# Moving the four-tap causal convolution from folded TensorE matmuls to VectorE multiply-adds, with its buffers, semaphores and start-up constants

A Trainium2 kernel in raw Bass, reviewed for correctness before it was run.

## The reference

~~~python
import numpy as np
import jax
import jax.numpy as jnp
def _softmax(x, axis=-1):
    return jax.nn.softmax(x, axis=axis)
def _gelu(x):
    return jax.nn.gelu(x, approximate=True)
def _silu(x):
    return jax.nn.silu(x)
def _sigmoid(x):
    return jax.nn.sigmoid(x)
def _layernorm(x, axis=-1, eps=1e-05):
    m = jnp.mean(x, axis=axis, keepdims=True)
    v = jnp.var(x, axis=axis, keepdims=True)
    return (x - m) / jnp.sqrt(v + eps)
def _scatter_add(tgt, idx, src, axis=0):
    return tgt.at[idx].add(src)
def _segment_sum(src, seg, n):
    return jax.ops.segment_sum(src, seg, n)
kernel_name = 'mk_recurrent_d1_jaxref_r4_f74a61'
def setup_inputs(seed: int=0):
    np.random.seed(seed)
    _w = jnp.asarray
    def _L0_attn_setup():
        import jax, jax.numpy as jnp
        import numpy as np
        B_, L_, D_ = (8, 512, 256)
        BD_ = 128
        DIN_ = 256
        NST_ = 16
        KC_ = 4
        DTR_ = 32
        def _silu(v):
            return v * jax.nn.sigmoid(v)
        def _forward(x, W_down, b_down, W_in, conv_w, conv_b, W_x, W_dt, b_dt, A_log, D_skip, W_out, ln_g, ln_b, W_up, b_up):
            h = x @ W_down + b_down
            xz = h @ W_in
            xc, z = jnp.split(xz, 2, axis=-1)
            L = xc.shape[1]
            xp = jnp.pad(xc, ((0, 0), (KC_ - 1, 0), (0, 0)))
            conv = conv_b + sum((xp[:, k:k + L, :] * conv_w[:, k] for k in range(KC_)))
            xc = _silu(conv)
            x_dbl = xc @ W_x
            dt_in = x_dbl[..., :DTR_]
            Bm = x_dbl[..., DTR_:DTR_ + NST_]
            Cm = x_dbl[..., DTR_ + NST_:]
            dt = jax.nn.softplus(dt_in @ W_dt + b_dt)
            A = -jnp.exp(A_log)
            def step(hprev, inp):
                dt_t, B_t, C_t, x_t = inp
                dA = jnp.exp(dt_t[:, :, None] * A)
                hnew = hprev * dA + (dt_t * x_t)[:, :, None] * B_t[:, None, :]
                y = jnp.einsum('bdn,bn->bd', hnew, C_t)
                return (hnew, y)
            h0 = jnp.zeros((xc.shape[0], DIN_, NST_), xc.dtype)
            seq = (dt.transpose(1, 0, 2), Bm.transpose(1, 0, 2), Cm.transpose(1, 0, 2), xc.transpose(1, 0, 2))
            _, ys = jax.lax.scan(step, h0, seq)
            y = ys.transpose(1, 0, 2) + D_skip * xc
            y = y * _silu(z)
            m = y @ W_out
            mu = m.mean(-1, keepdims=True)
            var = m.var(-1, keepdims=True)
            m = (m - mu) * jax.lax.rsqrt(var + 1e-05) * ln_g + ln_b
            return m @ W_up + b_up
        key = jax.random.key(seed)
        ks = jax.random.split(key, 10)
        s = 0.02
        x = jax.random.normal(ks[0], (B_, L_, D_), jnp.float32)
        W_down = jax.random.normal(ks[1], (D_, BD_), jnp.float32) * s
        b_down = jnp.zeros((BD_,), jnp.float32)
        W_in = jax.random.normal(ks[2], (BD_, 2 * DIN_), jnp.float32) * s
        conv_w = jax.random.normal(ks[3], (DIN_, KC_), jnp.float32) * 0.1
        conv_b = jnp.zeros((DIN_,), jnp.float32)
        W_x = jax.random.normal(ks[4], (DIN_, DTR_ + 2 * NST_), jnp.float32) * s
        W_dt = jax.random.normal(ks[5], (DTR_, DIN_), jnp.float32) * 0.1
        b_dt = jnp.full((DIN_,), -4.6, jnp.float32)
        A_log = jnp.log(jnp.broadcast_to(jnp.arange(1, NST_ + 1, dtype=jnp.float32), (DIN_, NST_)))
        D_skip = jnp.ones((DIN_,), jnp.float32)
        W_out = jax.random.normal(ks[6], (DIN_, BD_), jnp.float32) * s
        ln_g = jnp.ones((BD_,), jnp.float32)
        ln_b = jnp.zeros((BD_,), jnp.float32)
        W_up = jax.random.normal(ks[7], (BD_, D_), jnp.float32) * s
        b_up = jnp.zeros((D_,), jnp.float32)
        return dict(x=x, W_down=W_down, b_down=b_down, W_in=W_in, conv_w=conv_w, conv_b=conv_b, W_x=W_x, W_dt=W_dt, b_dt=b_dt, A_log=A_log, D_skip=D_skip, W_out=W_out, ln_g=ln_g, ln_b=ln_b, W_up=W_up, b_up=b_up)
    _L0_attn_in = _L0_attn_setup()
    def _L0_ffn_setup():
        import jax, jax.numpy as jnp
        import numpy as np
        B, T, D, H, E = (4, 512, 256, 512, 8)
        TOP_K = int(E * 0.25)
        key = jax.random.key(seed)
        ks = jax.random.split(key, 6)
        x = jax.random.normal(ks[0], (B, T, D), dtype=jnp.float32)
        gate = jax.random.normal(ks[1], (D, E), dtype=jnp.float32)
        W1 = jax.random.normal(ks[2], (E, D, H), dtype=jnp.float32) * D ** (-0.5)
        b1 = jnp.zeros((E, H), dtype=jnp.float32)
        W2 = jax.random.normal(ks[3], (E, H, D), dtype=jnp.float32) * H ** (-0.5)
        b2 = jnp.zeros((E, D), dtype=jnp.float32)
        return {'x': x, 'gate': gate, 'W1': W1, 'b1': b1, 'W2': W2, 'b2': b2}
    _L0_ffn_in = _L0_ffn_setup()
    _d = {'L0_attn_x': _L0_attn_in['x'], 'L0_attn_W_down': _L0_attn_in['W_down'], 'L0_attn_b_down': _L0_attn_in['b_down'], 'L0_attn_W_in': _L0_attn_in['W_in'], 'L0_attn_conv_w': _L0_attn_in['conv_w'], 'L0_attn_conv_b': _L0_attn_in['conv_b'], 'L0_attn_W_x': _L0_attn_in['W_x'], 'L0_attn_W_dt': _L0_attn_in['W_dt'], 'L0_attn_b_dt': _L0_attn_in['b_dt'], 'L0_attn_A_log': _L0_attn_in['A_log'], 'L0_attn_D_skip': _L0_attn_in['D_skip'], 'L0_attn_W_out': _L0_attn_in['W_out'], 'L0_attn_ln_g': _L0_attn_in['ln_g'], 'L0_attn_ln_b': _L0_attn_in['ln_b'], 'L0_attn_W_up': _L0_attn_in['W_up'], 'L0_attn_b_up': _L0_attn_in['b_up'], 'L0_ffn_gate': _L0_ffn_in['gate'], 'L0_ffn_W1': _L0_ffn_in['W1'], 'L0_ffn_b1': _L0_ffn_in['b1'], 'L0_ffn_W2': _L0_ffn_in['W2'], 'L0_ffn_b2': _L0_ffn_in['b2']}
    _x0 = _d['L0_attn_x']
    _d['L0_attn_x'] = jax.random.normal(jax.random.fold_in(jax.random.key(seed), 1), (16, 512, 256), dtype=_x0.dtype)
    del _x0
    return _d
def reference(L0_attn_x, L0_attn_W_down, L0_attn_b_down, L0_attn_W_in, L0_attn_conv_w, L0_attn_conv_b, L0_attn_W_x, L0_attn_W_dt, L0_attn_b_dt, L0_attn_A_log, L0_attn_D_skip, L0_attn_W_out, L0_attn_ln_g, L0_attn_ln_b, L0_attn_W_up, L0_attn_b_up, L0_ffn_gate, L0_ffn_W1, L0_ffn_b1, L0_ffn_W2, L0_ffn_b2):
    def _L0_attn_ref(x, W_down, b_down, W_in, conv_w, conv_b, W_x, W_dt, b_dt, A_log, D_skip, W_out, ln_g, ln_b, W_up, b_up):
        import jax, jax.numpy as jnp
        import numpy as np
        B_, L_, D_ = (8, 512, 256)
        BD_ = 128
        DIN_ = 256
        NST_ = 16
        KC_ = 4
        DTR_ = 32
        def _silu(v):
            return v * jax.nn.sigmoid(v)
        def _forward(x, W_down, b_down, W_in, conv_w, conv_b, W_x, W_dt, b_dt, A_log, D_skip, W_out, ln_g, ln_b, W_up, b_up):
            h = x @ W_down + b_down
            xz = h @ W_in
            xc, z = jnp.split(xz, 2, axis=-1)
            L = xc.shape[1]
            xp = jnp.pad(xc, ((0, 0), (KC_ - 1, 0), (0, 0)))
            conv = conv_b + sum((xp[:, k:k + L, :] * conv_w[:, k] for k in range(KC_)))
            xc = _silu(conv)
            x_dbl = xc @ W_x
            dt_in = x_dbl[..., :DTR_]
            Bm = x_dbl[..., DTR_:DTR_ + NST_]
            Cm = x_dbl[..., DTR_ + NST_:]
            dt = jax.nn.softplus(dt_in @ W_dt + b_dt)
            A = -jnp.exp(A_log)
            def step(hprev, inp):
                dt_t, B_t, C_t, x_t = inp
                dA = jnp.exp(dt_t[:, :, None] * A)
                hnew = hprev * dA + (dt_t * x_t)[:, :, None] * B_t[:, None, :]
                y = jnp.einsum('bdn,bn->bd', hnew, C_t)
                return (hnew, y)
            h0 = jnp.zeros((xc.shape[0], DIN_, NST_), xc.dtype)
            seq = (dt.transpose(1, 0, 2), Bm.transpose(1, 0, 2), Cm.transpose(1, 0, 2), xc.transpose(1, 0, 2))
            _, ys = jax.lax.scan(step, h0, seq)
            y = ys.transpose(1, 0, 2) + D_skip * xc
            y = y * _silu(z)
            m = y @ W_out
            mu = m.mean(-1, keepdims=True)
            var = m.var(-1, keepdims=True)
            m = (m - mu) * jax.lax.rsqrt(var + 1e-05) * ln_g + ln_b
            return m @ W_up + b_up
        return _forward(x, W_down, b_down, W_in, conv_w, conv_b, W_x, W_dt, b_dt, A_log, D_skip, W_out, ln_g, ln_b, W_up, b_up)
    def _L0_ffn_ref(x, gate, W1, b1, W2, b2):
        import jax, jax.numpy as jnp
        import numpy as np
        B, T, D, H, E = (4, 512, 256, 512, 8)
        TOP_K = int(E * 0.25)
        raw_gate = jax.nn.softmax(jnp.einsum('btd,de->bte', x, gate), axis=-1)
        topk_scores, topk_idx = jax.lax.top_k(raw_gate, TOP_K)
        mask = jax.nn.one_hot(topk_idx, E, dtype=raw_gate.dtype).sum(axis=-2)
        gate_topk = mask * raw_gate
        gate_topk = gate_topk / jnp.maximum(gate_topk.sum(axis=-1, keepdims=True), 1e-12)
        h = jax.nn.relu(jnp.einsum('btd,edh->beth', x, W1) + b1[None, :, None, :])
        expert_out = jnp.einsum('beth,ehd->betd', h, W2) + b2[None, :, None, :]
        out = jnp.einsum('bte,betd->btd', gate_topk, expert_out)
        return out
    x = L0_attn_x
    xn = _layernorm(x, axis=-1)
    s = _L0_attn_ref(xn, L0_attn_W_down, L0_attn_b_down, L0_attn_W_in, L0_attn_conv_w, L0_attn_conv_b, L0_attn_W_x, L0_attn_W_dt, L0_attn_b_dt, L0_attn_A_log, L0_attn_D_skip, L0_attn_W_out, L0_attn_ln_g, L0_attn_ln_b, L0_attn_W_up, L0_attn_b_up)
    g = _silu(_L0_ffn_ref(xn, L0_ffn_gate, L0_ffn_W1, L0_ffn_b1, L0_ffn_W2, L0_ffn_b2))
    x = x + s * g
    return x
_drawn_inputs = setup_inputs
def setup_inputs(seed=0):
    import zlib
    import numpy as np
    out = dict(_drawn_inputs(seed))
    spreads = {'L0_attn_b_down': (0.0, 0.8),
     'L0_attn_conv_b': (0.0, 0.42),
     'L0_attn_b_dt': (-4.599999904632568, 0.6),
     'L0_attn_D_skip': (1.0, 0.6),
     'L0_attn_ln_g': (1.0, 0.6),
     'L0_attn_ln_b': (0.0, 0.8),
     'L0_attn_b_up': (0.0, 0.1),
     'L0_ffn_b1': (0.0, 0.8),
     'L0_ffn_b2': (0.0, 0.8)}
    factors = {'L0_attn_W_down': 3.095,
     'L0_attn_W_in': 2.96,
     'L0_attn_conv_w': 8.0,
     'L0_attn_W_x': 8.0,
     'L0_attn_W_dt': 8.0,
     'L0_attn_A_log': 8.0,
     'L0_attn_W_out': 2.963}
    for name, (base, spread) in spreads.items():
        noise = np.random.default_rng([zlib.crc32(name.encode()), seed]).standard_normal(out[name].shape)
        drawn = base * np.exp(spread * noise) if base else spread * noise
        out[name] = jnp.asarray(drawn.astype(out[name].dtype))
    for name, factor in factors.items():
        out[name] = (out[name] * factor).astype(out[name].dtype)
    return out
~~~

## The kernel before

This version passed the check below.

Parts that the change does not touch are left out, as marked.

~~~python
from contextlib import ExitStack
import concourse.bass as bass
from concourse import mybir
ALU = mybir.AluOpType
ACT = mybir.ActivationFunctionType
AX = mybir.AxisListType
F32 = mybir.dt.float32
BF16 = mybir.dt.bfloat16
I32 = mybir.dt.int32
U32 = mybir.dt.uint32
P = 128
NSEQ, L, D = 16, 512, 256
TT = L // P
KD = D // P
BD = 128
DIN = 256
NH = DIN // P
NST = 16
TAPS = 4
DTR = 32
E, HID = 8, 512
KH = HID // P
TOP_K = 2
EPS = 1e-5
PAIRS = NST // 2
TOKENS = NSEQ * L
UNIT = 8
NU = TOKENS // (UNIT * P)
RING = 4
ROW = D + 2
SLOTS = 512
ST = SLOTS // P
REGION = TOKENS + SLOTS
NO_TOKEN = float(1 << 20)
TILE_PAIRS = 6
TILES = 3 * (2 * TILE_PAIRS + 1)
assert TILES >= (TOP_K * TOKENS + E * (SLOTS - 1)) // SLOTS
NT = TILES + 1
FRONT = ["V0", "V1", "Z0", "Z1", "X", "D0", "D1"]
BACK = ["M", "MT", "S0", "S1"]
JOB_AT = {(5, 0): "V0", (5, 1): "V1", (6, 0): "Z0", (6, 1): "Z1", (7, 0): "M", (8, 0): "X", (9, 0): "D0",
          (9, 1): "MT", (10, 0): "D1", (10, 1): "S0", (11, 0): "S1"}
STATES = 8
LAST_SUM = 4
# ... lines 45 to 58 left out
PAIR_LAG = {4: 4}, {4: 6}
FOUR_LAG = {4: 6}
SUM_LAG = {4: 8, 1: 5}
TILE_JOBS = ["h0", "h1", "h2", "h3", "T0", "T1", "o0", "o1"]
# ... lines 63 to 65 left out
MIXED = 4
MIX_AT = {}
# ... lines 68 to 71 left out
LAST_STEP = 2 * NST
# ... lines 73 to 79 left out
def build(nc, x, W_down, b_down, W_in, conv_w, conv_b, W_x, W_dt, b_dt, A_log, D_skip, W_out, ln_g, ln_b,
          W_up, b_up, gate, W1, b1, W2, b2, out, slots_dram, f_dram, s_dram):
    with ExitStack() as ctx:
        def sb(name, shape, dt=F32):
            return ctx.enter_context(nc.sbuf_tensor(name, shape, dt))
        def ps(name):
            return ctx.enter_context(nc.psum_tensor(name, [P, 512], F32))
        def sem(name):
            return ctx.enter_context(nc.semaphore(name))
        w_down = sb("w_down", [P, KD, BD])
        w_in = sb("w_in", [P, 2 * DIN])
        w_conv = sb("w_conv", [P, TAPS, DIN])
        w_x = sb("w_x", [P, NH, 2 * NST + DTR])
        w_dt = sb("w_dt", [64, DIN])
        w_out = sb("w_out", [P, NH, BD])
        w_up = sb("w_up", [P, D])
        w_up_g = sb("w_up_g", [P, D])
        w_gate = sb("w_gate", [P, KD, E])
        b1_c = sb("b1_c", [P, E, KH])
        b_down_c = sb("b_down_c", [P, 1])
        conv_w_c = sb("conv_w_c", [P, NH, TAPS])
        conv_b_c = sb("conv_b_c", [P, NH])
        b_dt_c = sb("b_dt_c", [P, NH])
        a_log_c = sb("a_log_c", [P, NH, NST])
# ... lines 104 to 107 left out
        ln_b_c = sb("ln_b_c", [P, 1])
        ln_b_wide = sb("ln_b_wide", [P, P])
        up_const = sb("up_const", [P, D])
        ident = sb("ident", [P, P])
        before = sb("before", [P, P])
        ones = sb("ones", [P, P])
        select = sb("select", [96, 2 * NST, P], BF16)
        lower = sb("lower", [P, E, E])
        eps_c = sb("eps_c", [P, 1])
        h_all = sb("h_all", [P, NSEQ, TAPS - 1 + L])
        gate_lo = sb("gate_lo", [P, TOKENS // P])
        gate_hi = sb("gate_hi", [P, TOKENS // P])
        tile_expert = sb("tile_expert", [P, NT])
        tile_table = sb("tile_table", [P, 2, NT], I32)
        list_end = sb("list_end", [P, E], I32)
        state = sb("state", [P, STATES, NH, L])
        c_wide = sb("c_wide", [P, 2, L])
        shared = sb("shared", [P, 11792])
        def part(*shape, of=shared):
            nonlocal taken
            size = 1
            for k in shape:
                size *= k
            flat = of[:, taken:taken + size]
            taken += size
            names = "abcd"[:len(shape)]
            if len(shape) == 1:
                return flat
            return flat.rearrange(f"p ({' '.join(names)}) -> p {' '.join(names)}",
                                  **{k: v for k, v in list(zip(names, shape))[1:]})
        taken = 0
        rows = [part(UNIT, ROW) for _ in range(RING)]
        pad_rows = part(ST, ROW)
        tap_diag = part(TAPS, NH, P)
        early = state[:, :, :, :].rearrange("p n h t -> p (n h t)")
        taken = 0
        xnT = [part(KD, UNIT * P, of=early) for _ in range(2)]
        above = part(UNIT, E, E, of=early)
        equal = part(UNIT, E, E, of=early)
        taken = 0
        w1 = [part(KD, HID) for _ in range(2)]
        w2 = [part(KH, D) for _ in range(2)]
        slot_rows = [part(ST, ROW) for _ in range(2)]
        slotT = part(KD, SLOTS)
        hT = part(KH, SLOTS)
        y_rows = [part(ST, D) for _ in range(2)]
        b2_wide = [part(D) for _ in range(2)]
        taken = 0
        f_rows = [part(TT, 2 * D) for _ in range(MIXED)]
        s_rows = [part(TT, D) for _ in range(MIXED - 1)]
        early = h_all[:, :, :].rearrange("p s t -> p (s t)")
        taken = 0
        s_rows.append(part(TT, D, of=early))
        x_rows = [part(TT, D, of=early) for _ in range(MIXED)]
        assert taken <= (NSEQ - 1) * (TAPS - 1 + L)
        ln_stats = sb("ln_stats", [P, UNIT, 6])
        ln_mv = sb("ln_mv", [P, UNIT, 2])
        ln_log = sb("ln_log", [P, UNIT])
        ln_rstd = sb("ln_rstd", [P, UNIT])
        logits = sb("logits", [P, UNIT, E])
        lexp = sb("lexp", [P, UNIT, E])
        prob = sb("prob", [P, UNIT, E])
        rank = sb("rank", [P, UNIT, E])
        mask = sb("mask", [P, 2, UNIT, E])
# ... lines 172 to 231 left out
        x_loaded0 = sem("x_loaded0")
        x_loaded1 = sem("x_loaded1")
        x_loaded2 = sem("x_loaded2")
        x_loaded3 = sem("x_loaded3")
        dve_consts = sem("dve_consts")
        pool_memset = sem("pool_memset")
        consts_ready = sem("consts_ready")
        iotas_ready = sem("iotas_ready")
        iotas_float = sem("iotas_float")
        taps_diag = sem("taps_diag")
        taps_wide = sem("taps_wide")
        w_made = sem("w_made")
        lnb_wide = sem("lnb_wide")
        lnb_up = sem("lnb_up")
        a_exp_ready = sem("a_exp_ready")
        a_ready = sem("a_ready")
        r_stats = sem("r_stats")
        r_rstd = sem("r_rstd")
        r_xn = sem("r_xn")
        r_turned = sem("r_turned")
# ... lines 252 to 346 left out
        m_stored = [m_stored0, m_stored1, m_stored2, m_stored3]
        def front_count(f, job):
            return f * len(FRONT) + FRONT.index(job) + 1
        def back_count(b, job):
# ... lines 351 to 353 left out
        def tile_of(k, q, t):
            return 6 * k + 3 * q + t, (q + t) % 2, 3 * k + (3 * q + t) // 2
        def later(s, n, back=4):
            return n >= back or not isinstance(s, int) or s > 0
        x_units = x.rearrange("s l d -> (s l) d").rearrange("(u c p) d -> u p c d", p=P, c=UNIT)
# ... lines 359 to 388 left out
        def _(sp):
# ... lines 390 to 469 left out
            for buf in range(2):
                sp.wait_ge(y_scattered[buf], 16 * ST * ((TILES + 1 - buf) // 2 + 1))
            sp.wait_ge(front_filled, front_count(NSEQ - 2, "Z1"))
            for d in range(MIXED):
                load_mix(d)
# ... lines 475 to 489 left out
        def _(pe):
# ... lines 491 to 515 left out
            def place_unit(u, j):
# ... lines 517 to 519 left out
                mm(pM[:, UNIT * E:2 * UNIT * E], ones[:, :], picks.rearrange("p c e -> p e c"),
                   start=True, stop=True).then_inc(r_place, 1)
            def spread(s, q, n):
                g = s * NST + n
# ... lines 524 to 526 left out
                if later(s, n, 2):
                    pe.wait_ge(drive_ready, g - 1)
                mm(pB[n % 2][:, :], select[:, n, :], bc[:, q, :], start=True, stop=True).then_inc(b_wide_ready, 1)
                if later(s, n, 1):
                    pe.wait_ge(c_copied, g)
                mm(pC[:, :], select[:, NST + n, :], bc[:, q, :], start=True, stop=True).then_inc(c_wide_ready, 1)
            def add_up(s, group):
                size = together(s)
# ... lines 535 to 538 left out
                if group == 0 and later(s, 0):
                    pe.wait_ge(y_read, s)
                for half in range(NH):
                    last = mm(pY[half][:, :], ident[:, :], state[:, (group * size + size - 1) % STATES, half, :],
                              start=(group == 0), stop=(group == NST // size - 1), skip_group_check=True)
                last.then_inc(summed, 1)
            def front_job(f, q, job, back_done):
                if job != FRONT[0] or later(f, 0):
                    pe.wait_ge(front_drained, front_count(f, job) - 1)
                if back_done is not None:
                    pe.wait_ge(back_drained, back_done)
                i = int(job[1]) if len(job) > 1 else 0
                if job[0] == "V":
                    for t in range(TAPS):
                        last = mm(pM[:, :], w_conv[:, t, i * P:(i + 1) * P], h_all[:, f, t:t + L],
                                  start=(t == 0), stop=(t == TAPS - 1))
                elif job[0] == "Z":
                    last = mm(pM[:, :], w_in[:, DIN + i * P:DIN + (i + 1) * P], h_all[:, f, TAPS - 1:],
                              start=True, stop=True)
                elif job == "X":
                    pe.wait_ge(silu_done, f + 1)
                    for k in range(NH):
                        last = mm(pM[0:64, :], w_x[:, k, :], xz[:, q, k, :], start=(k == 0), stop=(k == NH - 1))
                else:
                    last = mm(pM[:, :], w_dt[32:64, i * P:(i + 1) * P], xdbl[32:64, :], start=True, stop=True)
                last.then_inc(front_filled, 1)
            def back_job(b, job, front_done):
                pe.wait_ge(front_drained, front_done)
                if job != BACK[0]:
                    pe.wait_ge(back_drained, back_count(b, job) - 1)
                if job == "M":
                    pe.wait_ge(gated, b + 1)
                    for c in range(TT):
                        for k in range(NH):
# ... lines 573 to 588 left out
            def expert_job(k, q, t, job):
                i, buf, done = tile_of(k, q, t)
                at = TILE_JOBS.index(job)
                bank, part_no = pF[at % 2], int(job[1])
                pe.wait_ge(ffn_free[at % 2], 1 + 4 * i + at // 2)
                if job == "h0":
                    pe.wait_ge(ffn_free[1], 1 + 4 * i)
# ... lines 596 to 614 left out
                last.then_inc(ffn_filled, 1)
            def sequence(s, q, k=None, first=False, last=False):
                f_done, b_done = (s + 1) * len(FRONT), None
                def shared_bank_job(n, when):
# ... lines 619 to 626 left out
                for n in range(NST):
                    spread(s, q, n)
                    for b, group in groups_at(s, n, SUM_LAG):
                        add_up(b, group)
                    shared_bank_job(n, 0)
                    for t, job in tile_jobs(1 - q, n) if k is not None else []:
                        expert_job(k, 1 - q, t % 3, job)
                    shared_bank_job(n, 1)
            pe.wait_ge(consts_ready, 1)
            turn_unit(0, 0)
            pe.wait_ge(dve_consts, 4)
            pe.wait_ge(taps_diag, TAPS * NH)
            for t in range(TAPS):
                for half in range(NH):
                    at = (t % 2) * DIN + half * P
                    last = mm(pF[t // 2][:, at:at + P], ones[:, :], tap_diag[:, t, half, :], start=True, stop=True)
                last.then_inc(taps_wide, 1)
            pe.wait_ge(lnb_wide, 1)
            pe.wait_ge(w_ready, n_small)
            mm(pM[:, 0:D], ln_b_wide[:, :], w_up[:, :], start=True, stop=True).then_inc(lnb_up, 1)
            pe.wait_ge(w_first_ready, 16 * n_first)
            pe.wait_ge(w_made, TAPS + 2)
            project_unit(0, 0)
            pe.wait_ge(consts_ready, n_consts)
            def route_lap(lap, last=False):
                for j in range(RING):
                    u = lap * RING + j
                    place_unit(u, j)
                    if not last or j < RING - 1:
                        turn_unit(u + 1, (j + 1) % RING)
                        project_unit(u + 1, (j + 1) % RING)
# ... lines 658 to 671 left out
            last0.then_inc(ffn_filled, 1)
            ins.then_inc(ffn_filled, 1)
            with pe.Fori(0, TILE_PAIRS) as k:
                sequence(2 * k + 1, 1, k)
# ... lines 676 to 686 left out
        def _(act):
            act_fn, copy = nc.scalar.activation, nc.scalar.copy
            def rstd(count, step, stats, mv, log, dst):
                act.wait_ge(stats, 2 * count)
                act_fn(log, mv[:, :, 1], ACT.Ln, bias=eps_c[:, :]).then_inc(step, 1)
                act.wait_ge(step, 2 * count - 1)
                act_fn(dst, log, ACT.Exp, scale=-0.5).then_inc(step, 1)
            def unit_rstd(u):
                rstd(u + 1, r_rstd, r_stats, ln_mv, ln_log[:, :], ln_rstd[:, :])
            def drain_turned(u, j):
                for k in range(KD):
                    for half in range(2):
                        act.wait_ge(r_turned, 4 * u + 2 * k + half + 1)
                        copy(xnT[j % 2][:, k, half * L:(half + 1) * L], [pB[0], pB[1], pC, pY[0]][2 * k + half][:, :]
                             ).then_inc(r_turn_read, 1)
            def drain_bottleneck(u):
                for half in range(2):
                    act.wait_ge(r_h, 2 * u + half + 1)
                    act.sem_inc(act_passed, 1)
                    act_fn(h_all[:, 2 * u + half, TAPS - 1:], pF[half][:, :], ACT.Identity,
                           bias=b_down_c[:, :]).then_inc(r_h_read, 1)
            def unit_exp(u):
                act.wait_ge(r_step, 12 * u + 3)
                act_fn(lexp[:, :, :], lexp[:, :, :], ACT.Exp).then_inc(r_exp, 1)
            def c_copy(s, n):
                g = s * NST + n
                act.wait_ge(c_wide_ready, g + 1)
                if later(s, n, 2):
                    act.wait_ge(seen_ready, g - 1)
                copy(c_wide[:, n % 2, :], pC[:, :]).then_inc(c_copied, 1)
            def decays(s, q, n):
                g = s * NST + n
                if n == 0:
                    act.wait_ge(dt_ready, s + 1)
                if later(s, n, 2):
                    act.wait_ge(scanned, g - 1)
# ... lines 723 to 726 left out
            def drain_slots(i, job):
                part_no = int(job[1])
                act.wait_ge(ffn_filled, tile_pos(i - 1, job) if not isinstance(i, int) or i > 0 else part_no + 1)
                copy(slotT[:, part_no, :], pF[part_no][:, :]).then_inc(ffn_free[part_no], 1)
            def expert_drain(k, q, t, job):
                i, buf, done = tile_of(k, q, t)
                part_no = int(job[1])
                if job[0] == "h":
                    at = TILE_JOBS.index(job)
                    act.wait_ge(ffn_filled, tile_pos(i, job))
                    if job == "h0":
                        act.wait_ge(b1_tile_ready, i + 1)
                    act_fn(hT[:, part_no, :], pF[at % 2][:, :], ACT.Relu,
                           bias=b1_tile[:, buf, part_no:part_no + 1]).then_inc(ffn_free[at % 2], 1)
                elif job[0] == "T":
                    drain_slots(i + 1, job)
            def front_drain(f, q, job):
                act.wait_ge(front_filled, front_count(f, job))
                i = int(job[1]) if len(job) > 1 else 0
                if job[0] == "V":
                    if job == "V0" and (not isinstance(f, int) or f > 1):
                        act.wait_ge(gated, f - 1)
                    ins = act_fn(xz[:, q, i, :], pM[:, :], ACT.Identity, bias=conv_b_c[:, i:i + 1])
                elif job[0] == "Z":
                    ins = copy(xz[:, q, NH + i, :], pM[:, :])
                elif job == "X":
                    copy(xdbl[:, :], pM[0:64, :])
                    if later(f, 0):
                        act.wait_ge(b_wide_ready, f * NST - NST)
                        act.sem_inc(act_passed, 1)
                    ins = copy(bc[0:32, q, :], pM[0:32, :])
                else:
                    ins = act_fn(dt_v[:, i, :], pM[:, :], ACT.Identity, bias=b_dt_c[:, i:i + 1])
                ins.then_inc(front_drained, 1)
            def silu_front(f, q):
                act.wait_ge(front_drained, front_count(f, "Z1"))
                act_fn(xz[:, q, :, :], xz[:, q, :, :], ACT.Silu).then_inc(silu_done, 1)
            def middle_part(f):
                act.wait_ge(split_step, 2 * f + 1)
                copy(bc_mid[:, :], bc_rest[:, :]).then_inc(bc_mid_ready, 1)
            def shift_parts(f, q):
                act.wait_ge(split_step, 2 * f + 2)
                copy(bc[32:64, q, :], bc_mid[:, :]).then_inc(bc_shifted, 1)
                copy(bc[64:96, q, :], bc_rest[:, :]).then_inc(bc_shifted, 1)
            def dt_exps(f, q):
                act.wait_ge(negabs_ready, f + 1)
                act_fn(u_sb[:, q, :, :], dt_m[:, :, :], ACT.Exp).then_inc(dt_exp, 1)
                act.wait_ge(dt_exp, f + 1)
                act_fn(dt[:, q, :, :], u_sb[:, q, :, :], ACT.Ln, bias=1.0).then_inc(dt_ln, 1)
            def back_copy(b, job):
                act.wait_ge(back_filled, back_count(b, job))
                src = pM[:, :].rearrange("p (c m) -> p c m", c=TT) if job == "M" else pM[:, :]
                copy(m_sb if job == "M" else mnT, src).then_inc(back_drained, 1)
            def front_step(f, q, n, when):
                if JOB_AT.get((n, when)) in FRONT:
# ... lines 782 to 789 left out
            def back_step(b, n, when):
                if JOB_AT.get((n, when)) in ("M", "MT"):
                    back_copy(b, JOB_AT[n, when])
                if (n, when) == (8, 0):
                    rstd(b + 1, m_rstd_step, m_stats_step, m_mv, m_log[:, :], m_rstd[:, :])
            def sequence(s, q, k=None, first=False, last=False):
                for n in range(NST):
                    c_copy(s, n)
                    if n < NST - 1:
                        decays(s, q, n + 1)
                    for when in range(2):
                        if not last:
                            front_step(s + 1, 1 - q, n, when)
                        if not first:
                            back_step(s - 1, n, when)
                        for t, job in tile_jobs(1 - q, n) if k is not None and when == 0 else []:
                            expert_drain(k, 1 - q, t % 3, job)
                    if n == NST - 1 and not last:
                        decays(s + 1, 1 - q, 0)
                    if isinstance(s, int) and s >= NSEQ - 2:
                        mix_step((s - NSEQ + 2) * NST + n)
            def mix_step(step):
                for d in MIX_AT.get((step, "silu"), []):
                    act.wait_ge(m_added, d + 1)
                    both = f_rows[d % MIXED]
                    act_fn(both[:, :, 0:D], both[:, :, 0:D], ACT.Silu).then_inc(m_silu, 1)
            act.wait_ge(dve_consts, 4)
            unit_rstd(0)
            drain_turned(0, 0)
            act.wait_ge(w_first_ready, 16 * n_first)
            act.wait_ge(w_ready, n_small)
            act_fn(a_exp[:, :, :], a_log_c[:, :, :], ACT.Exp).then_inc(a_exp_ready, 1)
            act.wait_ge(a_exp_ready, 1)
            nc.scalar.mul(a_neg[:, :, :], a_exp[:, :, :], -1.0).then_inc(a_ready, 1)
            act.wait_ge(a_ready, 1)
            def route_lap(lap, last=False):
# ... lines 826 to 860 left out
        def _(dve):
# ... lines 862 to 885 left out
            def choose_unit(u, j):
                count = 12 * u
                def step(ins):
                    nonlocal count
                    ins.then_inc(r_step, 1)
                    count = count + 1
                    dve.wait_ge(r_step, count)
# ... lines 893 to 908 left out
                step(reduce(rank[:, :, :], above, AX.X, ALU.add))
                ts(mask[:, j % 2, :, :], rank[:, :, :], float(TOP_K), None, ALU.is_lt).then_inc(r_mask, 1)
                dve.wait_ge(r_mask, u + 1)
                step(tt(picked[:, :, :], mask[:, j % 2, :, :], prob[:, :, :], ALU.mult))
                step(reduce(psum_k, picked[:, :, :], AX.X, ALU.add))
            def weigh_unit(u, j):
                count = 15 * u
                def step2(ins):
                    nonlocal count
                    ins.then_inc(r_step2, 1)
                    count = count + 1
                    dve.wait_ge(r_step2, count)
# ... lines 921 to 950 left out
            def make_table():
                count = 0
                def step(ins):
                    nonlocal count
                    ins.then_inc(table_step, 1)
                    count += 1
                    dve.wait_ge(table_step, count)
# ... lines 958 to 992 left out
            def scan(s, q, n):
# ... lines 994 to 1007 left out
                tt(state[:, n % STATES, :, :], u_sb[:, q, :, :],
                   pB[n % 2][:, :].unsqueeze(1).broadcast_to([P, NH, L]), ALU.mult).then_inc(drive_ready, 1)
                dve.wait_ge(drive_ready, g + 1)
                dve.wait_ge(decay_ready, g + 1)
                place = state[:, n % STATES, :, :].rearrange("p h t -> p (h t)")
                nc.vector.tensor_tensor_scan(place, decay[:, n % 2, :, :].rearrange("p h t -> p (h t)"), place,
                                             0.0, ALU.mult, ALU.add).then_inc(scanned, 1)
            def pick_bias(i, buf):
                dve.wait_ge(b1_ready, 16)
                ts(expert_is[:, :], expert_no, tile_expert[:, bass.ds(i, 1)], None, ALU.is_equal).then_inc(b1_step, 1)
                dve.wait_ge(b1_step, 2 * i + 1)
                tt(b1_pick[:, :, :], b1_c[:, :, :].rearrange("p e c -> p c e"),
                   expert_is[:, :].unsqueeze(1).broadcast_to([P, KH, E]), ALU.mult).then_inc(b1_step, 1)
                dve.wait_ge(b1_step, 2 * i + 2)
                reduce(b1_tile[:, buf, :], b1_pick[:, :, :], AX.X, ALU.add).then_inc(b1_tile_ready, 1)
            def expert_drain(k, q, t, job):
# ... lines 1024 to 1032 left out
                if job[0] != "o":
                    return
                at, part_no = TILE_JOBS.index(job), int(job[1])
                if job == "o0":
                    dve.wait_ge(tile_loaded[buf], 48 * (done + 1))
                dve.wait_ge(ffn_filled, tile_pos(i, job))
                tt(y_rows[buf][:, 2 * part_no:2 * part_no + 2, :], pF[at % 2][:, :].rearrange("p (c d) -> p c d", c=2),
                   b2_wide[buf].unsqueeze(1).broadcast_to([P, 2, D]), ALU.add).then_inc(ffn_free[at % 2], 1)
                if job == "o1":
                    dve.wait_ge(ffn_free[1], 1 + 4 * i + at // 2 + 1)
                    dve.wait_ge(ffn_free[0], 1 + 4 * i + at // 2 + 1)
                    dve.sem_inc(y_ready, 1)
            def front_step(f, q, n, when):
                if (n, when) == (11, 1):
                    dve.wait_ge(front_drained, front_count(f, "D1"))
                    if later(f, 0):
                        dve.wait_ge(u_ready, f)
                    stt(dt_m[:, :, :], dt_v[:, :, :], -1.0, dt_v[:, :, :], ALU.mult, ALU.min).then_inc(
                        negabs_ready, 1)
                if (n, when) == (12, 1):
                    dve.wait_ge(dt_exp, f + 1)
                    ts(dt_m[:, :, :], u_sb[:, q, :, :], 1.0, 1.0, ALU.add, ALU.subtract).then_inc(onep_ready, 1)
                if (n, when) == (14, 0):
                    dve.wait_ge(dt_rest, 2 * (f + 1))
                    stt(dt[:, q, :, :], dt_v[:, :, :], 0.0, dt_m[:, :, :], ALU.max, ALU.add).then_inc(dt_ready, 1)
            def skip_term(b, qb):
                dve.wait_ge(summed, sums_before(b + 1))
# ... lines 1060 to 1063 left out
            def back_step(b, n, when):
# ... lines 1065 to 1074 left out
                if job in ("S0", "S1"):
# ... lines 1076 to 1081 left out
                    if j == 1:
                        dve.wait_ge(back_drained, back_count(b, "S1"))
                        dve.sem_inc(s_ready, 1)
            def sequence(s, q, k=None, first=False, last=False):
                for n in range(NST):
                    add_states_at(s, n)
# ... lines 1088 to 1099 left out
            def mix_step(step):
                for d in MIX_AT.get((step, "weigh"), []):
# ... lines 1102 to 1108 left out
                    for c in range(TT):
                        last = stt(both[:, c, 0:D], both[:, c, D:], gate_hi[:, d * TT + c:d * TT + c + 1],
                                   both[:, c, 0:D], ALU.mult, ALU.add)
                    last.then_inc(m_added, 1)
                for d in MIX_AT.get((step, "sum"), []):
                    dve.wait_ge(m_mixed, d + 1)
                    tt(x_rows[d % MIXED], s_rows[d % MIXED], x_rows[d % MIXED], ALU.add).then_inc(m_out, 1)
            nc.vector.memset(ones[:, :], 1.0).then_inc(dve_consts, 1)
            nc.vector.memset(eps_c[:, :], EPS).then_inc(dve_consts, 1)
            nc.vector.memset(h_all[:, :, 0:TAPS - 1], 0.0).then_inc(dve_consts, 1)
            nc.vector.memset(decay[:, :, :, 0:1], 0.0).then_inc(dve_consts, 1)
            dve.wait_ge(dve_consts, 4)
            measure_unit(0, 0, 0)
            normalise_unit(0, 0)
            dve.wait_ge(consts_ready, n_consts)
            dve.wait_ge(w_ready, n_small)
            for t in range(TAPS):
                for half in range(NH):
                    ts(tap_diag[:, t, half, :], ident[:, :], conv_w_c[:, half, t:t + 1], None, ALU.mult).then_inc(
                        taps_diag, 1)
            ts(ln_b_wide[:, :], ones[:, :], ln_b_c[:, :], None, ALU.mult).then_inc(lnb_wide, 1)
            for t in range(TAPS):
                dve.wait_ge(taps_wide, 2 * (t // 2) + 2)
                at = (t % 2) * DIN
                tt(w_conv[:, t, :], w_in[:, 0:DIN], pF[t // 2][:, at:at + DIN], ALU.mult).then_inc(w_made, 1)
            dve.wait_ge(lnb_up, 1)
            tt(up_const[:, :], up_const[:, :], pM[:, 0:D], ALU.add).then_inc(w_made, 1)
            ts(w_up_g[:, :], w_up[:, :], ln_g_c[:, :], None, ALU.mult).then_inc(w_made, 1)
            dve.wait_ge(w_made, TAPS + 2)
            vcopy(iotas[:, :], iotas_i[:, :]).then_inc(iotas_float, 1)
            dve.wait_ge(iotas_float, 1)
            vcopy(next_slot[:, :], list_start).then_inc(iotas_float, 1)
            nc.vector.memset(restart[:, :, :], 1.0).then_inc(iotas_float, 1)
            dve.wait_ge(iotas_float, 3)
            nc.vector.memset(restart[:, :, 0:1], 0.0).then_inc(iotas_float, 1)
            dve.wait_ge(iotas_float, 4)
            def route_lap(lap, last=False):
                for j in range(RING):
                    u = lap * RING + j
                    there_is_next = not last or j < RING - 1
                    if there_is_next:
                        measure_unit(u + 1, (j + 1) % RING, lap + (j + 1) // RING)
                    choose_unit(u, j)
                    if there_is_next:
                        normalise_unit(u + 1, (j + 1) % RING)
                    weigh_unit(u, j)
            with dve.Fori(0, NU // RING - 1) as lap:
                route_lap(lap)
            route_lap(NU // RING - 1, last=True)
            nc.vector.memset(pad_rows, 0.0).then_inc(pads_made, 1)
            dve.wait_ge(pads_made, 1)
            nc.vector.memset(pad_rows[:, :, D], NO_TOKEN).then_inc(pads_made, 1)
            make_table()
            dve.wait_ge(front_drained, front_count(0, "X"))
            tt(bc_rest[:, :], xdbl[0:32, :], bc[0:32, 0, :], ALU.subtract).then_inc(split_step, 1)
            dve.wait_ge(bc_mid_ready, 1)
            tt(bc_rest[:, :], bc_rest[:, :], bc_mid[:, :], ALU.subtract).then_inc(split_step, 1)
            front_step(0, 0, 11, 1)
            front_step(0, 0, 12, 1)
            dve.wait_ge(onep_ready, 1)
            tt(dt_m[:, :, :], u_sb[:, 0, :, :], dt_m[:, :, :], ALU.subtract).then_inc(dt_rest, 1)
            dve.wait_ge(dt_rest, 1)
            dve.wait_ge(dt_ln, 1)
            tt(dt_m[:, :, :], dt_m[:, :, :], dt[:, 0, :, :], ALU.add).then_inc(dt_rest, 1)
            front_step(0, 0, 14, 0)
            dve.wait_ge(dt_ready, 1)
            dve.wait_ge(silu_done, 1)
            tt(u_sb[:, 0, :, :], dt[:, 0, :, :], xz[:, 0, 0:NH, :], ALU.mult).then_inc(u_ready, 1)
            sequence(0, 0, first=True)
            pick_bias(0, 0)
# ... lines 1179 to 1193 left out
        def _(pool):
            tt, copy = nc.gpsimd.tensor_tensor, nc.gpsimd.tensor_copy
            def scatter_unit(u, j):
                pool.wait_ge(r_slots, u + 1)
                pool.sem_inc(pool_passed, 1)
                for c in range(UNIT):
                    for index in (slot_lo, slot_hi):
                        nc.gpsimd.indirect_dma_start(
                            slots_dram, bass.IndirectOffsetOnAxis(ap=index[:, j, c:c + 1], axis=0),
                            rows[j][:, c, :], None).then_inc(r_scattered[j], 16)
            def scatter_tile(k, q, t, half):
                i, buf, done = tile_of(k, q, t)
                pool.wait_ge(index_ready, i + 1)
                pool.wait_ge(ffn_free[half], 1 + 4 * i + 4)
                pool.sem_inc(pool_passed, 1)
                for c in range(2 * half, 2 * half + 2):
# ... lines 1210 to 1213 left out
            def see(s, n):
# ... lines 1215 to 1217 left out
                tt(state[:, n % STATES, :, :], state[:, n % STATES, :, :],
                   c_wide[:, n % 2, :].unsqueeze(1).broadcast_to([P, NH, L]), ALU.mult).then_inc(seen_ready, 1)
            def front_step(f, q, n):
                if n == 9:
                    pool.wait_ge(front_drained, front_count(f, "X"))
                    tt(bc_rest[:, :], xdbl[0:32, :], bc[0:32, q, :], ALU.subtract).then_inc(split_step, 1)
                if n == 11:
# ... lines 1225 to 1232 left out
                if n == 14:
                    pool.wait_ge(dt_ready, f + 1)
                    pool.wait_ge(silu_done, f + 1)
                    tt(u_sb[:, q, :, :], dt[:, q, :, :], xz[:, q, 0:NH, :], ALU.mult).then_inc(u_ready, 1)
            def gate_y(b, qb):
                pool.wait_ge(y_read, b + 1)
                tt(skip[:, :, :], skip[:, :, :], xz[:, qb, NH:, :], ALU.mult).then_inc(gated, 1)
            def mix_step(step):
                for d in MIX_AT.get((step, "product"), []):
# ... lines 1242 to 1245 left out
                    if d == NSEQ - 1:
                        pool.wait_ge(s_ready, NSEQ)
                    tt(s_rows[d % MIXED], block_out, f_rows[d % MIXED][:, :, 0:D], ALU.mult).then_inc(m_mixed, 1)
            def sequence(s, q, k=None, first=False, last=False, tiles_before=0):
                for n in range(NST):
                    see(s, n)
# ... lines 1252 to 1258 left out
                    if isinstance(s, int) and s >= NSEQ - 2:
                        mix_step((s - NSEQ + 2) * NST + n)
            nc.gpsimd.memset(ident[:, :], 0.0).then_inc(pool_memset, 1)
            nc.gpsimd.memset(before[:, :], 1.0).then_inc(pool_memset, 1)
            nc.gpsimd.memset(lower[:, :, :], 1.0).then_inc(pool_memset, 1)
# ... lines 1264 to 1271 left out
            for width, step, per_partition in ((E, REGION, 0), (E, 2 * P, 2), (E, 1, 0), (16, SLOTS, 0), (NT, 1, 0)):
                ins = nc.gpsimd.iota(iotas_i[:, at:at + width], pattern=[[step, width]], base=0,
                                     channel_multiplier=per_partition)
                ins.then_inc(iotas_ready, 1)
                at += width
            pool.wait_ge(consts_ready, 3)
# ... lines 1278 to 1280 left out
            for part_no in range(3):
                pool.wait_ge(select_ready, 1 + part_no)
                nc.gpsimd.affine_select(out=select[:, :, :], in_=select[:, :, :], compare_op=ALU.not_equal, fill=1.0,
                                        base=-32 * part_no, pattern=[[-1, 2 * NST], [0, P]],
                                        channel_multiplier=1).then_inc(select_ready, 1)
            pool.wait_ge(dve_consts, 2)
            for buf in range(2):
                for c in range(ST):
# ... lines 1289 to 1303 left out
_INS = ["L0_attn_x", "L0_attn_W_down", "L0_attn_b_down", "L0_attn_W_in", "L0_attn_conv_w", "L0_attn_conv_b",
# ... lines 1305 to 1307 left out
def kernel(**inputs):
# ... lines 1309 to 1314 left out
    for name in _INS:
        a = _np.ascontiguousarray(inputs[name])
        arrays[f"in_{name}_dram"] = a
        args.append(nc.dram_tensor(f"in_{name}_dram", a.shape, _mybir.dt.from_np(a.dtype), kind="ExternalInput").ap())
    args.append(nc.dram_tensor("out_0_dram", (NSEQ, L, D), _mybir.dt.from_np(_np.dtype("float32")),
                               kind="ExternalOutput").ap())
    f32 = _mybir.dt.from_np(_np.dtype("float32"))
    args.append(nc.dram_tensor("slots_dram", (E * REGION + SLOTS, ROW), f32).ap())
    args.append(nc.dram_tensor("f_dram", (TOP_K * TOKENS, D), f32).ap())
    args.append(nc.dram_tensor("s_dram", (TOKENS, D), f32).ap())
# ... lines 1325 to 1328 left out
~~~

## The change

The earlier version folded the depthwise convolution into four scaled copies of the input projection, so each V job ran four accumulating matmuls over a zero-padded `h_all`. This version runs one plain projection matmul per half. ScalarE drains it into `dt_v`, which is idle at that point, and VectorE applies the four taps and the bias into `xz` in a new `convolve` step. The folded weights, the tap set-up matmuls, the padding columns and their semaphores go away, leaving TensorE with a quarter of the V work.

~~~diff
--- before.py
+++ after.py
@@ -87,9 +87,8 @@
         def sem(name):
             return ctx.enter_context(nc.semaphore(name))
         w_down = sb("w_down", [P, KD, BD])
         w_in = sb("w_in", [P, 2 * DIN])
-        w_conv = sb("w_conv", [P, TAPS, DIN])
         w_x = sb("w_x", [P, NH, 2 * NST + DTR])
         w_dt = sb("w_dt", [64, DIN])
         w_out = sb("w_out", [P, NH, BD])
         w_up = sb("w_up", [P, D])
@@ -113,9 +112,9 @@
         ones = sb("ones", [P, P])
         select = sb("select", [96, 2 * NST, P], BF16)
         lower = sb("lower", [P, E, E])
         eps_c = sb("eps_c", [P, 1])
-        h_all = sb("h_all", [P, NSEQ, TAPS - 1 + L])
+        h_all = sb("h_all", [P, NSEQ, L])
         gate_lo = sb("gate_lo", [P, TOKENS // P])
         gate_hi = sb("gate_hi", [P, TOKENS // P])
         tile_expert = sb("tile_expert", [P, NT])
         tile_table = sb("tile_table", [P, 2, NT], I32)
@@ -137,9 +136,8 @@
                                   **{k: v for k, v in list(zip(names, shape))[1:]})
         taken = 0
         rows = [part(UNIT, ROW) for _ in range(RING)]
         pad_rows = part(ST, ROW)
-        tap_diag = part(TAPS, NH, P)
         early = state[:, :, :, :].rearrange("p n h t -> p (n h t)")
         taken = 0
         xnT = [part(KD, UNIT * P, of=early) for _ in range(2)]
         above = part(UNIT, E, E, of=early)
@@ -158,9 +156,9 @@
         early = h_all[:, :, :].rearrange("p s t -> p (s t)")
         taken = 0
         s_rows.append(part(TT, D, of=early))
         x_rows = [part(TT, D, of=early) for _ in range(MIXED)]
-        assert taken <= (NSEQ - 1) * (TAPS - 1 + L)
+        assert taken <= (NSEQ - 1) * L
         ln_stats = sb("ln_stats", [P, UNIT, 6])
         ln_mv = sb("ln_mv", [P, UNIT, 2])
         ln_log = sb("ln_log", [P, UNIT])
         ln_rstd = sb("ln_rstd", [P, UNIT])
@@ -237,10 +235,10 @@
         pool_memset = sem("pool_memset")
         consts_ready = sem("consts_ready")
         iotas_ready = sem("iotas_ready")
         iotas_float = sem("iotas_float")
-        taps_diag = sem("taps_diag")
-        taps_wide = sem("taps_wide")
+        conv_step = sem("conv_step")
+        conv_ready = sem("conv_ready")
         w_made = sem("w_made")
         lnb_wide = sem("lnb_wide")
         lnb_up = sem("lnb_up")
         a_exp_ready = sem("a_exp_ready")
@@ -548,13 +546,11 @@
                 if back_done is not None:
                     pe.wait_ge(back_drained, back_done)
                 i = int(job[1]) if len(job) > 1 else 0
                 if job[0] == "V":
-                    for t in range(TAPS):
-                        last = mm(pM[:, :], w_conv[:, t, i * P:(i + 1) * P], h_all[:, f, t:t + L],
-                                  start=(t == 0), stop=(t == TAPS - 1))
+                    last = mm(pM[:, :], w_in[:, i * P:(i + 1) * P], h_all[:, f, :], start=True, stop=True)
                 elif job[0] == "Z":
-                    last = mm(pM[:, :], w_in[:, DIN + i * P:DIN + (i + 1) * P], h_all[:, f, TAPS - 1:],
+                    last = mm(pM[:, :], w_in[:, DIN + i * P:DIN + (i + 1) * P], h_all[:, f, :],
                               start=True, stop=True)
                 elif job == "X":
                     pe.wait_ge(silu_done, f + 1)
                     for k in range(NH):
@@ -633,20 +629,14 @@
                         expert_job(k, 1 - q, t % 3, job)
                     shared_bank_job(n, 1)
             pe.wait_ge(consts_ready, 1)
             turn_unit(0, 0)
-            pe.wait_ge(dve_consts, 4)
-            pe.wait_ge(taps_diag, TAPS * NH)
-            for t in range(TAPS):
-                for half in range(NH):
-                    at = (t % 2) * DIN + half * P
-                    last = mm(pF[t // 2][:, at:at + P], ones[:, :], tap_diag[:, t, half, :], start=True, stop=True)
-                last.then_inc(taps_wide, 1)
+            pe.wait_ge(dve_consts, 3)
             pe.wait_ge(lnb_wide, 1)
             pe.wait_ge(w_ready, n_small)
             mm(pM[:, 0:D], ln_b_wide[:, :], w_up[:, :], start=True, stop=True).then_inc(lnb_up, 1)
             pe.wait_ge(w_first_ready, 16 * n_first)
-            pe.wait_ge(w_made, TAPS + 2)
+            pe.wait_ge(w_made, 2)
             project_unit(0, 0)
             pe.wait_ge(consts_ready, n_consts)
             def route_lap(lap, last=False):
                 for j in range(RING):
@@ -702,9 +692,9 @@
             def drain_bottleneck(u):
                 for half in range(2):
                     act.wait_ge(r_h, 2 * u + half + 1)
                     act.sem_inc(act_passed, 1)
-                    act_fn(h_all[:, 2 * u + half, TAPS - 1:], pF[half][:, :], ACT.Identity,
+                    act_fn(h_all[:, 2 * u + half, :], pF[half][:, :], ACT.Identity,
                            bias=b_down_c[:, :]).then_inc(r_h_read, 1)
             def unit_exp(u):
                 act.wait_ge(r_step, 12 * u + 3)
                 act_fn(lexp[:, :, :], lexp[:, :, :], ACT.Exp).then_inc(r_exp, 1)
@@ -743,12 +733,15 @@
             def front_drain(f, q, job):
                 act.wait_ge(front_filled, front_count(f, job))
                 i = int(job[1]) if len(job) > 1 else 0
                 if job[0] == "V":
-                    if job == "V0" and (not isinstance(f, int) or f > 1):
+                    if job == "V0" and later(f, 0):
+                        act.wait_ge(dt_ready, f)
+                        act.sem_inc(act_passed, 1)
+                    ins = copy(dt_v[:, i, :], pM[:, :])
+                elif job[0] == "Z":
+                    if job == "Z0" and (not isinstance(f, int) or f > 1):
                         act.wait_ge(gated, f - 1)
-                    ins = act_fn(xz[:, q, i, :], pM[:, :], ACT.Identity, bias=conv_b_c[:, i:i + 1])
-                elif job[0] == "Z":
                     ins = copy(xz[:, q, NH + i, :], pM[:, :])
                 elif job == "X":
                     copy(xdbl[:, :], pM[0:64, :])
                     if later(f, 0):
@@ -759,8 +752,9 @@
                     ins = act_fn(dt_v[:, i, :], pM[:, :], ACT.Identity, bias=b_dt_c[:, i:i + 1])
                 ins.then_inc(front_drained, 1)
             def silu_front(f, q):
                 act.wait_ge(front_drained, front_count(f, "Z1"))
+                act.wait_ge(conv_ready, f + 1)
                 act_fn(xz[:, q, :, :], xz[:, q, :, :], ACT.Silu).then_inc(silu_done, 1)
             def middle_part(f):
                 act.wait_ge(split_step, 2 * f + 1)
                 copy(bc_mid[:, :], bc_rest[:, :]).then_inc(bc_mid_ready, 1)
@@ -812,9 +806,9 @@
                 for d in MIX_AT.get((step, "silu"), []):
                     act.wait_ge(m_added, d + 1)
                     both = f_rows[d % MIXED]
                     act_fn(both[:, :, 0:D], both[:, :, 0:D], ACT.Silu).then_inc(m_silu, 1)
-            act.wait_ge(dve_consts, 4)
+            act.wait_ge(dve_consts, 3)
             unit_rstd(0)
             drain_turned(0, 0)
             act.wait_ge(w_first_ready, 16 * n_first)
             act.wait_ge(w_ready, n_small)
@@ -1041,9 +1035,26 @@
                 if job == "o1":
                     dve.wait_ge(ffn_free[1], 1 + 4 * i + at // 2 + 1)
                     dve.wait_ge(ffn_free[0], 1 + 4 * i + at // 2 + 1)
                     dve.sem_inc(y_ready, 1)
+            def convolve(f, q):
+                dve.wait_ge(front_drained, front_count(f, "V1"))
+                if not isinstance(f, int) or f > 1:
+                    dve.wait_ge(gated, f - 1)
+                for i in range(NH):
+                    last = ts(xz[:, q, i, :], dt_v[:, i, :], conv_w_c[:, i, TAPS - 1:TAPS], conv_b_c[:, i:i + 1],
+                              ALU.mult, ALU.add)
+                for back in range(1, TAPS):
+                    last.then_inc(conv_step, 1)
+                    dve.wait_ge(conv_step, (TAPS - 1) * f + back)
+                    tap = TAPS - 1 - back
+                    for i in range(NH):
+                        last = stt(xz[:, q, i, back:], dt_v[:, i, :L - back], conv_w_c[:, i, tap:tap + 1],
+                                   xz[:, q, i, back:], ALU.mult, ALU.add)
+                last.then_inc(conv_ready, 1)
             def front_step(f, q, n, when):
+                if (n, when) == (6, 0):
+                    convolve(f, q)
                 if (n, when) == (11, 1):
                     dve.wait_ge(front_drained, front_count(f, "D1"))
                     if later(f, 0):
                         dve.wait_ge(u_ready, f)
@@ -1114,28 +1125,19 @@
                     dve.wait_ge(m_mixed, d + 1)
                     tt(x_rows[d % MIXED], s_rows[d % MIXED], x_rows[d % MIXED], ALU.add).then_inc(m_out, 1)
             nc.vector.memset(ones[:, :], 1.0).then_inc(dve_consts, 1)
             nc.vector.memset(eps_c[:, :], EPS).then_inc(dve_consts, 1)
-            nc.vector.memset(h_all[:, :, 0:TAPS - 1], 0.0).then_inc(dve_consts, 1)
             nc.vector.memset(decay[:, :, :, 0:1], 0.0).then_inc(dve_consts, 1)
-            dve.wait_ge(dve_consts, 4)
+            dve.wait_ge(dve_consts, 3)
             measure_unit(0, 0, 0)
             normalise_unit(0, 0)
             dve.wait_ge(consts_ready, n_consts)
             dve.wait_ge(w_ready, n_small)
-            for t in range(TAPS):
-                for half in range(NH):
-                    ts(tap_diag[:, t, half, :], ident[:, :], conv_w_c[:, half, t:t + 1], None, ALU.mult).then_inc(
-                        taps_diag, 1)
             ts(ln_b_wide[:, :], ones[:, :], ln_b_c[:, :], None, ALU.mult).then_inc(lnb_wide, 1)
-            for t in range(TAPS):
-                dve.wait_ge(taps_wide, 2 * (t // 2) + 2)
-                at = (t % 2) * DIN
-                tt(w_conv[:, t, :], w_in[:, 0:DIN], pF[t // 2][:, at:at + DIN], ALU.mult).then_inc(w_made, 1)
             dve.wait_ge(lnb_up, 1)
             tt(up_const[:, :], up_const[:, :], pM[:, 0:D], ALU.add).then_inc(w_made, 1)
             ts(w_up_g[:, :], w_up[:, :], ln_g_c[:, :], None, ALU.mult).then_inc(w_made, 1)
-            dve.wait_ge(w_made, TAPS + 2)
+            dve.wait_ge(w_made, 2)
             vcopy(iotas[:, :], iotas_i[:, :]).then_inc(iotas_float, 1)
             dve.wait_ge(iotas_float, 1)
             vcopy(next_slot[:, :], list_start).then_inc(iotas_float, 1)
             nc.vector.memset(restart[:, :, :], 1.0).then_inc(iotas_float, 1)
@@ -1158,8 +1160,9 @@
             nc.vector.memset(pad_rows, 0.0).then_inc(pads_made, 1)
             dve.wait_ge(pads_made, 1)
             nc.vector.memset(pad_rows[:, :, D], NO_TOKEN).then_inc(pads_made, 1)
             make_table()
+            convolve(0, 0)
             dve.wait_ge(front_drained, front_count(0, "X"))
             tt(bc_rest[:, :], xdbl[0:32, :], bc[0:32, 0, :], ALU.subtract).then_inc(split_step, 1)
             dve.wait_ge(bc_mid_ready, 1)
             tt(bc_rest[:, :], bc_rest[:, :], bc_mid[:, :], ALU.subtract).then_inc(split_step, 1)
~~~

## The check

The check is the build for the chip, then a run in the instruction-level simulator with its race detector on. The run must end, and the outputs must be finite and agree with the reference within bounds. The ways it can end:

A. it passes
B. a data race: two accesses to the same memory (SBUF, PSUM or DRAM) that nothing orders, a PSUM bank conflict among them
C. a semaphore race: a wait that different increments can meet, or an increment or clear that is not ordered with a wait and can change what the wait sees
D. deadlock or hang: instructions wait on each other for ever, whether the build finds the cycle, the simulator stops, or the run times out
E. NaN or inf turns up in an output or on the way
F. wrong values: finite, but they differ from the reference by more than the check allows
G. a read of memory that was never written or still holds another tile's data, or an access out of bounds
H. the build refuses the kernel: no space, an operand or instruction that the hardware rules do not allow, or a check of the builder such as low-precision accumulation
I. the chip stops the program with an error

## The review, before the run

**`dt_v`, now used twice per sequence.**
- The V0 drain overwrites what the softplus of `f-1` read. The last reader is the `stt` at (14, 0), which carries `dt_ready`. The drain waits `act.wait_ge(dt_ready, f)`, and the count after front `f-1` is exactly `f`. The (11, 1) reader is earlier in VectorE order.
- D0 then overwrites `dt_v` after the convolution has read it. D0 needs X drained, X needs `silu_done`, and `silu_front` waits `conv_ready >= f+1`. So ScalarE has observed the convolution's end before it drains D0.
- `convolve` reads only after `front_drained >= 7f+2`, which covers both V halves.

**`xz[:, q, 0:NH]`, now written by VectorE.**
- The old occupant is `f-2`. Its skip-term read is on VectorE, and its `u_sb` product (on VectorE for front 0) and gate are on Pool. `gated >= f-1` covers both.
- TensorE's X read for `f-2` precedes its X drain, and so precedes V1 of `f`.
- The Z half is protected by the same `gated` wait, moved to Z0.
- For `f` of 0 or 1 there is no earlier occupant.

**Semaphore counts.**
- `conv_step` gains three per call, and the waits are `3f+1`, `3f+2` and `3f+3`. Only VectorE increments it, in order.
- `conv_ready` gains one per `f`, starting with the explicit `convolve(0, 0)`.
- An increment on `last` covers the half before it. The passing version relies on the same thing with `m_added`.
- `dve_consts` now has three memsets. The waits shown are 3, 3 and 3, with Pool still at 2.
- `w_made` has two increments and both waits are 2.

**Deadlock, the place deserving least trust.** VectorE now stalls at (6, 0) on `gated` and on V1.
- In the old version ScalarE waited for `gated` at V0, (5, 0). V1 on TensorE waits for V0's drain, and `spread` of step 6 follows V1.
- VectorE therefore could not finish scan 6 until the gate was done. The skip term and `gate_y` must already depend only on work before that point, assuming the hidden loop runs the scan before `front_step`.
- V1's drain needs TensorE and ScalarE work of step 5, and VectorE has finished its own step 5 by then.
- ScalarE issues the decays for step 7 before its step-6 front work, and `silu_front` must come between Z1 and X. No cycle appears.
- At start-up `convolve(0, 0)` follows `make_table`. ScalarE's silu then waits on the table work, which appears to need nothing after that silu. Part of that function is not shown.

**Arithmetic.** Tap 3 multiplies the current position and adds the bias. Tap `3-back` multiplies position `t-back` into `xz[:, q, i, back:]`. This is the reference's left padding with zeros. The first `ts` writes all 512 columns, so nothing is read unwritten. The in-place `stt` uses identical input and output addresses, and a semaphore wait separates successive taps. The Trainium skill's VectorE page says the pipeline drain alone does not make a same-engine read-after-write safe, so that wait is needed, and it is there.

**Shapes and space.**
- Operands are fp32 and start at partition 0, and both pointer scalars are fp32 `[P, 1]`.
- The V matmul writes 512 fp32 columns, one bank.
- Mix buffers in `h_all` take 5 × 1024 = 5120 elements, under 15 × 512 = 7680. They are loaded after Z1 of sequence 14, TensorE's last read of that region.
- `shared` still peaks at 11792 in the expert layout.

**Constants and start-up.** `w_in` was already read by Z jobs after the same load waits. `conv_w_c` was already read on VectorE after `w_ready`. `conv_b_c` is ordered through ScalarE's load waits and `front_drained`. `pF` is first used by `project_unit`, so removing the tap matmuls drops no needed wait.

**Remaining doubt.** Hidden lines could hold a stale `dve_consts` or `w_made` count, or a reader of `act_passed` that the extra increment would upset. Nothing shown suggests either.

Chances: A 0.82, B 0.05, C 0.02, D 0.06, E 0.01, F 0.02, G 0.01, H 0.01, I 0.00.

Forecast: A

## The result

The version passed the check.

## Why

The run ended, the race detector reported nothing, and the values agreed. The lines shown account for most of that.

**`dt_v` holds two things per front.** First it holds the V projection, then the dt pre-activation.
- On the way in, the old contents belong to front `f-1`. Their last reader is VectorE's `stt` at (14, 0), which carries `.then_inc(dt_ready, 1)`. There is one increment per front, so after fronts 0 to `f-1` the count is `f`. ScalarE's V0 drain waits `act.wait_ge(dt_ready, f)`. For `f` of 2 or more ScalarE has already waited for that count in `decays(f - 1, ...)` at `n == 0`, one sequence step earlier in its order, so there the new wait restates an order that exists.
- On the way out, D0 must not overwrite `dt_v` while taps are being read. `silu_front` waits `act.wait_ge(conv_ready, f + 1)`, and TensorE's X job waits `silu_done`. D0 is drained only after X, so the convolution is finished by then. Without the `conv_ready` wait, Silu could also read `xz` while it was being accumulated.

**`xz[:, q, 0:NH]` has a new writer.** VectorE writes it in place of ScalarE's V drain. The old wait at V0, had it stayed, would still have reached this write through the V1 drain that `convolve` waits for, but V0 now writes `dt_v` and that wait is gone from it. `convolve` carries its own `dve.wait_ge(gated, f - 1)`. The Z half is still written by ScalarE, and its wait moved to Z0, the first Z write. With `gated` at `f-1`, backs 0 to `f-2` are gated, and `f-2` is the last occupant with the same parity. The wait in `convolve` alone would not hold back ScalarE's Z0 drain, which writes the half that `gate_y` reads.

**The taps accumulate in place.** Each round reads what the previous one wrote. `last.then_inc(conv_step, 1)` is followed by a wait for `(TAPS - 1) * f + back`, which is 3f+1, 3f+2 and 3f+3. Three increments per call match this exactly. A multiplier of `TAPS` would ask for 5 at `f` = 1 when only 4 had arrived, and VectorE would hang.

**Changed totals.** `dve_consts` lost one memset, and the waits changed from 4 to 3. `w_made` lost four increments, and the waits changed from `TAPS + 2` to 2. One stale total would have hung the start-up.

**No cycle at (6, 0).** In code order, step 5 precedes step 6 on every engine.
- VectorE's wait needs V1 drained, which is ScalarE's step 5.
- Before that drain ScalarE issues `decays` for step 6, which waits `scanned` at `g - 1`. With g = 16s + 6 that is 16s + 5, so scans 0 to 4 suffice.
- TensorE's `spread` for step 5 waits `drive_ready` at `g - 1`, which is 16s + 4, so drives 0 to 3 suffice.

VectorE has issued all of these before (6, 0), if its loop runs each scan in its own step. The waits that pass through Pool and the expert tiles are not counted here.

**Arithmetic.** The first `ts` writes all 512 columns with tap 3 and the bias. The later taps start at column `back` and read `dt_v[:, i, :L - back]`. This equals left padding with zeros, so the padding columns of `h_all` were no longer needed. Extending the first write from column 0 over the whole row also removes any unwritten read.

**Not settled.** VectorE's loop body and the place of `skip_term` are among the lines left out. That the gate never waits on something behind (6, 0) is therefore shown by the run, not by the lines. The role of `act_passed` and the exact place of `silu_front` are not shown either; the run says no more than that neither did harm here. No variant with one of these waits removed was run. The slips above are reasoned, not run.

## On a chip

The pass says nothing of speed: by the Trainium skill's SBUF page, a VectorE instruction with two SBUF inputs, such as the new `stt`, can block against a GpSimd instruction that reads SBUF, and Pool does much of the work in this loop. How closely the simulator's ScalarE functions match the chip's tables, and so how the error bounds would come out there, is not settled by anything shown.

## The review in hindsight

The forecast was right. The deciding step was to treat `dt_v` as a buffer with two lives and close both ends: `dt_ready` at count `f` on the way in, and `conv_ready` through Silu and X on the way out. Following the old `gated` wait to one place per writer closed the `xz` question in the same way.

The deadlock paragraph was looser than it needed to be. It said that "VectorE has finished its own step 5 by then" without counting. The waits `scanned` at 16s + 5 and `drive_ready` at 16s + 4 ask for no more than scans 0 to 4 and drives 0 to 3; the waits through Pool and the expert tiles would still have to be counted.

Its argument about `gated` rested on the order inside a loop body that is left out, and the review said so. The 0.06 it kept for D was a fair price for that.

## What to carry to other kernels

When work moves from one engine to another, check for each wait that protected the old write what now orders the new writer, and what orders any write that stays behind; the answer may be a wait placed again or a chain that already passes through one. When an idle buffer gets a second use, check both ends of the loan: the last reader before it and the next writer after it. When instructions that increment a semaphore are removed, recount every absolute wait on it. In an in-place chain on VectorE, check that a semaphore wait or an explicit drain separates dependent steps, because the Trainium skill's VectorE page measures stale reads between consecutive instructions without a semaphore.
